# A change to a kernel

A Trainium2 kernel in raw Bass. Each change is traced through the code before it is run; then its result is given, and at the end why.

## The inputs

From the reference program:

~~~python
kernel_name = 'mk_sandwich_d1_jaxref_r4_401f01'
_drawn_inputs = setup_inputs
def setup_inputs(seed: int=0):
    np.random.seed(seed)
    _w = jnp.asarray
    def _L0_attn_setup():
        import jax, jax.numpy as jnp
        import numpy as np
        EMBED_DIM = 256
        NUM_HEADS = 16
        HEAD_DIM = EMBED_DIM // NUM_HEADS
        BATCH = 2
        SEQ = 512
        key = jax.random.key(seed)
        ks = jax.random.split(key, 9)
        f16 = jnp.float16
        def w(k):
            return (jax.random.normal(k, (EMBED_DIM, EMBED_DIM), dtype=jnp.float32) * 0.02).astype(f16)
        def b(k):
            return (jax.random.normal(k, (EMBED_DIM,), dtype=jnp.float32) * 0.02).astype(f16)
        hidden = (jax.random.normal(ks[0], (BATCH, SEQ, EMBED_DIM), dtype=jnp.float32) * 0.5).astype(f16)
        return {'hidden_states': hidden, 'wq': w(ks[1]), 'bq': b(ks[2]), 'wk': w(ks[3]), 'bk': b(ks[4]), 'wv': w(ks[5]), 'bv': b(ks[6]), 'wo': w(ks[7]), 'bo': b(ks[8])}
    _L0_attn_in = _L0_attn_setup()
    def _L0_ffn_setup():
        import jax, jax.numpy as jnp
        import numpy as np
        D, F, E, K = (256, 688, 8, 2)
        key = jax.random.key(seed)
        k0, k1, k2, k3, k4 = jax.random.split(key, 5)
        s = 0.02
        x = jax.random.normal(k0, (2, 128, D), jnp.float32)
        Ws = jax.random.normal(k1, (D, E), jnp.float32) * s
        bs = jnp.zeros((E,), jnp.float32)
        Wg = jax.random.normal(k2, (E, D, F), jnp.float32) * s
        Wu = jax.random.normal(k3, (E, D, F), jnp.float32) * s
        Wd = jax.random.normal(k4, (E, F, D), jnp.float32) * s
        return {'x': x, 'Ws': Ws, 'bs': bs, 'Wg': Wg, 'Wu': Wu, 'Wd': Wd}
    _L0_ffn_in = _L0_ffn_setup()
    _d = {'L0_attn_hidden_states': _L0_attn_in['hidden_states'], 'L0_attn_wq': _L0_attn_in['wq'], 'L0_attn_bq': _L0_attn_in['bq'], 'L0_attn_wk': _L0_attn_in['wk'], 'L0_attn_bk': _L0_attn_in['bk'], 'L0_attn_wv': _L0_attn_in['wv'], 'L0_attn_bv': _L0_attn_in['bv'], 'L0_attn_wo': _L0_attn_in['wo'], 'L0_attn_bo': _L0_attn_in['bo'], 'L0_ffn_Ws': _L0_ffn_in['Ws'], 'L0_ffn_bs': _L0_ffn_in['bs'], 'L0_ffn_Wg': _L0_ffn_in['Wg'], 'L0_ffn_Wu': _L0_ffn_in['Wu'], 'L0_ffn_Wd': _L0_ffn_in['Wd']}
    _x0 = _d['L0_attn_hidden_states']
    _d['L0_attn_hidden_states'] = jax.random.normal(jax.random.fold_in(jax.random.key(seed), 1), (8, 512, 256), dtype=_x0.dtype)
    del _x0
    return _d
def setup_inputs(seed=0):
    import zlib
    import numpy as np
    out = dict(_drawn_inputs(seed))
    spreads = {'L0_ffn_bs': (0.0, 0.1)}
    factors = {}
    for name, (base, spread) in spreads.items():
        noise = np.random.default_rng([zlib.crc32(name.encode()), seed]).standard_normal(out[name].shape)
        drawn = base * np.exp(spread * noise) if base else spread * noise
        out[name] = jnp.asarray(drawn.astype(out[name].dtype))
    for name, factor in factors.items():
        out[name] = (out[name] * factor).astype(out[name].dtype)
    return out
~~~

## The kernel

This version passes the check below. Parts that the changes do not touch are left out, as marked.

~~~python
from contextlib import ExitStack
import concourse.bass as bass
from concourse import mybir
ALU = mybir.AluOpType
ACT = mybir.ActivationFunctionType
AX = mybir.AxisListType
F32 = mybir.dt.float32
F16 = mybir.dt.float16
BF16 = mybir.dt.bfloat16
U32 = mybir.dt.uint32
P = 128
B, T, D = 8, 512, 256
H, HD = 16, 16
KD = D // P
# ... lines 15 to 19 left out
FR = F - (FC - 1) * P
# ... lines 21 to 32 left out
TS = 2 * P
# ... lines 34 to 36 left out
ROWS = E * REGION + (SPARE_TILES + 1) * TS
RESULTS = B * T + (E + SPARE_TILES + 1) * TS
W = D + 4
FIRST_TILE = 4 * G + 2
M_MAX = B * T // TS
WOVEN = G * B - FIRST_TILE
GAP = 7
HOT = 16
EARLY_TILES = WOVEN + GAP
LATER_TILES = TILES - EARLY_TILES
CP = FC // 2
GU_UP = (FC - 1) * P
GU_LAST = 2 * GU_UP
GU = GU_LAST + P // 2 + FR
UP_ROWS = GU - GU_LAST
# ... lines 52 to 75 left out
def build(nc, x, wq, wk, wv, wo, bq, bk, bv, bo, ws, bs, wg, wu, wd, out):
    x1_dram = nc.dram_tensor("x1_rows", [NT * P, D], F16).ap()
    xs_dram = nc.dram_tensor("dispatch_rows", [ROWS, W // 2], F32).ap()
    ys_dram = nc.dram_tensor("expert_rows", [RESULTS, D], F32).ap()
    outer = ExitStack()
    with outer:
# ... lines 82 to 86 left out
        bank = [outer.enter_context(nc.psum_tensor(f"bank{i}", [P, 512], F32)) for i in range(8)]
        keep = {
            "ident": sb(outer, "ident", [P, P], F16),
            "gu": [sb(outer, f"gu_part{i}", [P, E * KD * GU], F16) for i in range(2)],
# ... lines 91 to 104 left out
        attention(nc, sb, sem, spare, bank, keep, x, wq, wk, wv, wo, bq, bk, bv, bo, ws, bs, wg, wu, wd,
                  x1_dram, xs_dram, ys_dram)
        x1_all = sb(outer, "x1_all", [P, NT, D], F16)
        x1_in = sem("x1_in")
        experts(nc, sb, sem, spare, bank, keep, x1_all, x1_in, x1_dram, xs_dram, ys_dram, out)
# ... lines 110 to 115 left out
def scatter_rows(gp, keep, xs_dram, part, parts):
    n = TOP * QT
    for i in range(part * n // parts, (part + 1) * n // parts):
        t, r = i // TOP, i % TOP
        gp.indirect_dma_start(
            out=xs_dram[:, :], in_=keep["rows"][:, t, r, :], in_offset=None,
            out_offset=bass.IndirectOffsetOnAxis(ap=keep["slot"][:, t, r:r + 1], axis=0),
        ).then_inc(keep["scattered"], 16)
def attention(nc, sb, sem, spare, bank, keep, x, wq, wk, wv, wo, bq, bk, bv, bo, ws, bs, wg, wu, wd,
              x1_dram, xs_dram, ys_dram):
# ... lines 126 to 129 left out
    with stack:
# ... lines 131 to 145 left out
        before = sb(stack, "before", [P, P], F16)
# ... lines 147 to 149 left out
        tile_xT = [sb(stack, f"tile_xT{j}", [P, KD, TS], F16) for j in range(2)]
# ... lines 151 to 214 left out
        both = sb(stack, "both", [P, QT, E], F16)
# ... lines 216 to 226 left out
        last_gu = [part[:, (E - 1) * KD * GU:E * KD * GU].rearrange("p (k c) -> p k c", k=KD) for part in keep["gu"]]
# ... lines 228 to 230 left out
        alone += [part[:, :, :].rearrange("p k t -> p (k t)") for part in tile_xT]
        k_alone = [alone[J * g:J * (g + 1)] for g in range(G)]
        S_BANK, ST_BANK = (bank[0], bank[1]), (bank[2], bank[3])
        PV_BANK, Q_BANK, K_BANK, M_BANK = bank[4], bank[5], bank[6], bank[7]
        X_BANK, Y_BANK, C_BANK = K_BANK, M_BANK, Q_BANK
        M16, C16 = M_BANK[:, :].bitcast(F16), C_BANK[:, :].bitcast(F16)
        TILE_XT16 = PV_BANK[:, 0:KD * TS // 2].bitcast(F16)
        spares = pT[:, 0:(SPARE_TILES + 1) * (TS // P) * W].rearrange("p (e t w) -> p e t w", t=TS // P, w=W)
        OUT = PV_BANK[:, :].rearrange("p (t j c) -> p t j c", t=QT, j=J)
# ... lines 240 to 260 left out
        tile_xT_out = sem("tile_xT_out")
        up_mm = sem("tile_up_mm")
# ... lines 263 to 297 left out
        e1_ready = sem("e1_ready")
        slot_ready = sem("slot_ready")
        cut_ready = sem("cut_ready")
        ids_ready = sem("ids_ready")
        spare_ready = sem("spare_ready")
        copy_ready = sem("copy_ready")
        zeros_out = sem("zeros_out")
        dve_chain = sem("dve_chain")
        ws_chain = sem("ws_chain")
        y16_ready = sem("y16_ready")
        alone_zero = sem("alone_zero")
        alone_in = [sem(f"alone_in{g}") for g in range(G)]
        piece_in = [sem(f"piece_in{j}") for j in range(2)]
        hi_ready = sem("hi_ready")
        scaled_ready = sem("scaled_ready")
        pool_low = sem("pool_low")
        dve_low = sem("dve_low")
        LAST = G * B - 1
        EARLY_AT = ({"q": (1, 2), "k": (3, 4), "v": (5,), "max": (6, 7), "attT": (7, 8), "xnT": (10, 11)},
                    {"q": (1, 2), "k": (3, 4), "v": (5,), "max": (6, 7), "y0": (0,), "y1": (2,)},
                    {"q": (1, 2), "k": (3, 4), "v": (5,), "max": (6, 7), "xn2T": (11,)},
                    {"q": (1, 2), "k": (3, 4), "v": (5,), "max": (6, 7), "logits": (1,), "ranks": (8,)})
        TILE_AT = ({"q": (1,), "k": (3,), "v": (5,), "max": (7,), "attT": (9,), "xnT": (11,)},
                   {"y0": (1,), "y1": (3,), "q": (5,), "max": (7,), "k": (9,), "v": (11,)},
                   {"q": (1,), "k": (3,), "v": (5,), "max": (7,), "xn2T": (11,)},
                   {"logits": (1,), "q": (3,), "k": (5,), "max": (7,), "ranks": (9,), "v": (11,)})
        AT_TILE_T = 6
        AT_UP = {2 * c: c for c in range(FC)}
        AT_DOWN, AT_LATE_DOWN = {7: 0, 9: 1, 11: 2}, {1: 3, 3: 4, 5: 5}
        def steps(grp, what):
            return (EARLY_AT if grp < FIRST_TILE else TILE_AT)[grp % G].get(what, ())
        def evicted_at(grp, what):
            if grp >= FIRST_TILE:
                at = grp * NF + steps(grp, what)[-1]
                return at + 1 if what == "v" else at
            return grp * NF + {"q": 3, "k": 5, "v": 7, "max": 8, "attT": 9, "xnT": 11, "y0": 1, "y1": 3, "xn2T": 12}[what]
        def subject(grp, what):
            b = grp // G
            if what in ("q", "k", "v"):
                return grp + 3 if grp + 3 <= LAST else None
            if what == "max":
                return grp + 1 if grp < LAST else None
            if what == "xnT":
                return b + 1 if b < B - 1 else None
            return b - 1 if b else None
        NAMES = ("q", "k", "v", "max", "attT", "xnT", "y0", "y1", "xn2T", "logits", "ranks")
        EVICT_AT = {}
        for grp_ in range(G * B):
            for what_ in NAMES[:9]:
                if steps(grp_, what_) and subject(grp_, what_) is not None:
                    EVICT_AT.setdefault(evicted_at(grp_, what_), []).append((what_, subject(grp_, what_)))
        PLAN_OF = [0] + [1 + n // G for n in range(EARLY_TILES - 1)]
        PLANNED = {p: [n for n in range(EARLY_TILES) if PLAN_OF[n] == p] for p in range(PLAN_OF[-1] + 1)}
        FIRST_PLAN = 3
        NB = CP + 1
        def gap_block(m, n):
            gate_bank, up_bank = S_BANK[(CP * m + min(n, CP - 1)) % 2], ST_BANK[(CP * m + min(n, CP - 1)) % 2]
            if n < CP - 1:
                return slice(0, P), n, slice(0, 2 * TS), gate_bank[:, :], up_bank[:, :]
            if n == CP - 1:
                return slice(0, P), n, slice(0, TS), gate_bank[:, 0:TS], gate_bank[:, TS:2 * TS]
            both = up_bank[:, 0:TS]
            return slice(0, FR), CP - 1, slice(TS, 2 * TS), both[0:FR, :], both[P // 2:P // 2 + FR, :]
        def y_of(n):
            return y_sb if n < WOVEN or (n - WOVEN) % 2 else gap_y if n < EARLY_TILES - 1 else last_early_rows(keep)
        VALUES_AT = {8: (0, 1), 9: (2, 3), 10: (4, 5), 11: (6,)}
        LATE_AT = {0: (7,), 2: (8, 9), 3: (10, 11)}
        AT_TAKE_ATT, AT_TAKE_V = 4, 7
        AT_NEXT_NORM = ((0, 0), (0, 1), (0, 1), (0, 5), (0, 6))
        AT_FINISH = ((1, 4), (1, 5), (1, 6), (1, 7), (2, 1), (2, 2), (2, 3), (2, 4), (2, 5), (2, 6), (2, 9), (2, 10))
        AT_PLAN = ((1, 8), (1, 9), (1, 10), (1, 11))
        AT_ROUTE = ((3, 2), (3, 3), (3, 3), (3, 4), (3, 5), (3, 6))
        AT_SLOTS = ((3, 10), (3, 10), (3, 11), (3, 11))
        AT_SCATTER = ((0, 1), (0, 2), (1, 0), (1, 2))
        HOME = {"q": 0, "max": 0, "k": 1, "y0": 1, "logits": 1, "ranks": 1, "v": 2, "attT": 2, "xnT": 2, "y1": 2,
                "xn2T": 2}
        TAIL_HOME = {"attT": 0, "y0": 1, "y1": 0, "xn2T": 0, "logits": 1, "ranks": 1}
        def uses_of():
            use, count = {}, [0, 0, 0]
            def add(what, of, home):
                use[what, of] = (home, count[home])
                count[home] += 1
            add("xnT", 0, 2)
            for g in range(G - 1):
                for what in ("q", "k", "v"):
                    add(what, g, HOME[what])
            add("max", 0, 0)
            for grp in range(G * B):
                for i in range(NF):
                    for what in NAMES:
                        if steps(grp, what)[:1] == (i,) and subject(grp, what) is not None:
                            add(what, subject(grp, what), HOME[what] if grp < FIRST_TILE else 0)
            early = tuple(count)
            for what in ("attT", "y0", "y1", "xn2T", "logits", "ranks"):
                add(what, B - 1, TAIL_HOME[what])
            return use, early
        USE, EARLY_USES = uses_of()
        MISC = (Q_BANK, K_BANK, M_BANK)
        FILLED, TAKEN = (q_filled, k_filled, m_filled), (q_taken, k_taken, m_taken)
        def wait_filled(eng, key):
            home, n = USE[key]
            eng.wait_ge(FILLED[home], n + 1)
        def wait_taken(eng, key):
            home, n = USE[key]
            eng.wait_ge(TAKEN[home], n + 1)
        def filled(key):
            return FILLED[USE[key][0]]
        def taken(key):
            return TAKEN[USE[key][0]]
        def misc(key):
            return MISC[USE[key][0]]
        PIECES = 3 * E
        EARLY = 5
        HELD = 3 * (E - 1)
        PIECES_OF = [2] * G + [1] * (2 * G) + [0] * G + [2, 1]
        LAST_PIECES = len(PIECES_OF) - 1
        PIECES_AT = {(grp // G, grp % G): tuple(range(EARLY + sum(PIECES_OF[:grp]), EARLY + sum(PIECES_OF[:grp + 1])))
                     for grp in range(G * B)}
        POOLED = tuple(range(EARLY)) + tuple(PIECES_AT[0, g][0] for g in range(G))
        LOW_RANK = [sum((m in POOLED) == (n in POOLED) for m in range(n)) for n in range(PIECES)]
        HIGH_AT = (6, 0, 5, 6)
        LOW_AT = ((8, 9), (2, 3), (7, 8), (8, 9))
        CLEARS = 2 * G
        def stage_of(n):
            which = n % 3
            if which == 1:
                return stage[n % 2][:, :]
            return stage[n % 2][:, 0:KD * F]
        def landed(n):
            return sum(16 * (4 if m % 3 == 1 else 1) for m in range(n % 2, n + 1, 2))
        def places(n, part):
            e, which = n // 3, n % 3
            if which == 1:
                return ((keep["wd"][part][:, e * (FC * D):(e + 1) * (FC * D)], stage_of(n)),)
            dst = keep["gu"][part][:, e * (KD * GU):(e + 1) * (KD * GU)].rearrange("p (k c) -> p k c", k=KD)
            src = stage_of(n).rearrange("p (k f) -> p k f", k=KD)
            at, last_at = (0, GU_LAST) if which == 0 else (GU_UP, GU_LAST + P // 2)
            return ((dst[:, :, at:at + GU_UP], src[:, :, 0:GU_UP]),
                    (dst[:, :, last_at:last_at + FR], src[:, :, GU_UP:F]))
        with nc.Block() as block:
            @block.sync
            def _(sp):
                def load_x(dst, b, signal):
                    sp.dma_start(dst[:, :, :], x_v[b, :, :, :]).then_inc(signal, 16)
                def load_piece(n):
                    e, which, signal = n // 3, n % 3, piece_in[n % 2]
                    if n >= 2:
# ... lines 445 to 456 left out
                def load_tile(n):
# ... lines 458 to 465 left out
                    sp.dma_start(xin[:, :, :], xs_dram[bass.ds(row, TS), :].rearrange("(t p) d -> p t d", p=P)
# ... lines 467 to 531 left out
                sp.dma_start(xs_dram[E * REGION:, :].rearrange("(e p t) w -> p e (t w)", p=P, t=TS // P),
# ... lines 533 to 546 left out
                for e in range(E):
                    row = sp.value_load(fill_u[0:1, e:e + 1], min_val=0, max_val=ROWS - TS)
                    sp.dma_start(xs_dram[bass.ds(row, TS), :].rearrange("(p t) w -> p (t w)", p=P),
# ... lines 550 to 556 left out
                for j in range(2):
                    row = sp.value_load(keep["table"][0:1, 0, j:j + 1], min_val=0, max_val=ROWS - TS)
                    sp.dma_start(first_later_rows(keep, j), xs_dram[bass.ds(row, TS), :].rearrange("(t p) d -> p t d", p=P)
                                 ).then_inc(keep["xin_in"][j], 16)
            @block.gpsimd
            def _(pool):
# ... lines 563 to 581 left out
                ch.link(gp.iota(spare_ids[:, :, :], [[TS, SPARE_TILES + 1], [1, TS // P]],
                                base=B * T + E * TS, channel_multiplier=TS // P, **any_f))
                ch.link(gp.iota(ids[:, :, :], [[P, QT], [0, TOP]], base=0, channel_multiplier=1, **any_f))
                pool.sem_inc(ids_ready, 1)
                for part in keep["gu"]:
                    ch.link(gp.memset(part[:, :].rearrange("p (r c) -> p r c", c=GU)[:, :, GU_LAST + FR:GU_LAST + P // 2],
                                      0.0))
                ch.link(gp.memset(before[:, :], 0.0))
                ch.link(gp.affine_select(out=before[:, :], in_=before[:, :], compare_op=ALU.is_ge, fill=1.0,
                                         base=0, pattern=[[-1, P]], channel_multiplier=1))
                rsqrt(0)
                ch.link(gp.iota(iota8[:, :], [[1, E]], base=0, channel_multiplier=0,
                                allow_small_or_imprecise_dtypes=True))
                ch.link(gp.iota(keep["fill"][:, :], [[REGION, E]], base=0, channel_multiplier=0,
                                allow_small_or_imprecise_dtypes=True))
                ch.link(gp.iota(keep["next"][:, :], [[REGION, E + 1]], base=0, channel_multiplier=0,
                                allow_small_or_imprecise_dtypes=True))
                ch.link(gp.memset(one8[:, :], 1.0))
                ch.link(gp.iota(iota_t[:, :], [[TS, G]], base=TS, channel_multiplier=0, **any_f))
                ch.link(gp.iota(iota_s[:, :], [[1, G]], base=0, channel_multiplier=0, **any_f))
                ch.link(gp.memset(mask[:, :], 0.0))
                diagonal = mask[:, T - P:T]
                ch.link(gp.affine_select(out=diagonal, in_=diagonal, compare_op=ALU.is_ge,
                                         fill=MASK * INV_SCALE, base=0, pattern=[[-1, P]], channel_multiplier=1))
                for g in range(G):
                    last = gp.memset(va[:, g, :, :, HD:HD + 1], 1.0)
                    if g < G - 1:
                        ch.link(last)
                last.then_inc(const_ready, 1)
                def low_part(n):
                    pool.wait_ge(scaled_ready, LOW_RANK[n] + 1)
                    for (dst, src), (high, _) in zip(places(n, 1), places(n, 0)):
                        last = gp.tensor_tensor(dst, src, high, ALU.subtract)
                    last.then_inc(pool_low, 1)
                def cut(grp, c):
                    pool.wait_ge(p_ready, NF * grp + J * (c + 1) + 2)
                    tiles = TILES_OF[c]
                    at = P_COL[tiles[0], 0]
                    banks = pT[:, at:at + J * width(tiles)].rearrange("p (j n) -> p j n", j=J)
                    for kt in tiles:
                        at = P_COL[kt, 0] - P_COL[tiles[0], 0]
                        diagonal = banks[:, :, at:at + P]
                        last = gp.affine_select(out=diagonal, in_=diagonal, compare_op=ALU.is_ge, fill=0.0, base=0,
                                                pattern=[[0, J], [1, P]], channel_multiplier=-1)
                    last.then_inc(cut_ready, 1)
                def take_tile(n):
                    pool.wait_ge(tile_in, 16 * n + 16)
                    if n >= 2:
                        pool.wait_ge(tile_y_ready, n - 1)
                        pool.wait_ge(keep["ys_early"], 32 * (n - 1))
                    gp.tensor_copy(dest[n % 2][:, :], xin[:, :, :].bitcast(U32)[:, :, D // 2])
                    gp.tensor_scalar(share[n % 2][:, :], xin[:, :, D // 2 + 1], 1.0 / (WSCALE * HSCALE), None, ALU.mult
                                     ).then_inc(tile_taken, 1)
                def tile_low(n, m):
                    pool.wait_ge(h1_ready, 4 * n + m + 1)
                    cols = slice(0, 2 * TS) if m < CP - 1 else slice(0, TS)
                    gp.tensor_tensor(h2[:, m, cols], hid[:, m, cols], h1[:, m, cols], ALU.subtract
                                     ).then_inc(h2_ready, 1)
                def store_tile(n):
                    pool.wait_ge(tile_y_ready, n + 1)
                    if n:
                        pool.wait_ge(keep["ys_early"], 32 * n)
                    else:
                        pool.wait_ge(keep["cleared"], 16 * CLEARS)
                    for t in range(TS // P):
                        gp.indirect_dma_start(
                            out=ys_dram[:, :], in_=y_of(n)[:, t, :], in_offset=None,
                            out_offset=bass.IndirectOffsetOnAxis(ap=dest[n % 2][:, t:t + 1], axis=0),
                            compute_op=ALU.add,
                        ).then_inc(keep["ys_early"], 16)
                def batch(b):
                    first, in_last, scattering = b == 0, b == B - 1, b >= 2
                    for g in range(G):
                        for c in range(CUTS):
                            at = (g, c)
                            if at == (0, 0) and not in_last:
                                rsqrt(1 if first else 3 * b - 1)
                            cut(G * b + g, c)
                            n = G * b + g - FIRST_TILE
                            if n >= 0:
                                tile_low(n, c)
                            if n >= 1 and c == 0:
                                store_tile(n - 1)
                            if n >= -1 and c == 1:
                                take_tile(n + 1)
                            if at == (1, 1) and not first:
                                rsqrt(3 * b - (1 if in_last else 0))
                            if at == (2, 0) and not first:
                                rsqrt(3 * b + 1 - (1 if in_last else 0))
                            if first and c == 0:
                                low_part(PIECES_AT[b, g][0])
                            if at in AT_SCATTER and scattering:
                                if at == AT_SCATTER[0]:
                                    pool.wait_ge(slot_ready, b - 1)
                                    pool.wait_ge(copy_ready, b - 1)
                                scatter_rows(gp, keep, xs_dram, AT_SCATTER.index(at), len(AT_SCATTER))
                for n in range(EARLY):
                    low_part(n)
                for b in range(B):
                    batch(b)
                store_tile(WOVEN - 1)
                pool.wait_ge(slot_ready, B - 1)
                pool.wait_ge(copy_ready, B - 1)
                scatter_rows(gp, keep, xs_dram, 0, 2)
                take_tile(WOVEN + 1)
                scatter_rows(gp, keep, xs_dram, 1, 2)
                rsqrt(3 * B - 2)
                store_tile(WOVEN)
                take_tile(WOVEN + 2)
                rsqrt(3 * B - 1)
                store_tile(WOVEN + 1)
                take_tile(WOVEN + 3)
                pool.wait_ge(xn_ready, B)
                wait_filled(pool, ("xnT", B - 1))
                gp.iota(iota_m, [[TS, M_MAX]], base=0, channel_multiplier=0, **any_f).then_inc(later_consts, 1)
                gp.iota(iota_i, [[1, LATER_TILES]], base=0, channel_multiplier=0, **any_f).then_inc(later_consts, 1)
                gp.iota(iota9, [[1, E + 1]], base=0, channel_multiplier=0, **any_f).then_inc(later_consts, 1)
                gp.memset(one9, 1.0).then_inc(later_consts, 1)
                gp.iota(pad_ids, [[TS, E], [1, TS // P]], base=B * T, channel_multiplier=TS // P, **any_f
                        ).then_inc(later_consts, 1)
                store_tile(WOVEN + 2)
                take_tile(WOVEN + 4)
                store_tile(WOVEN + 3)
                take_tile(WOVEN + 5)
                pool.wait_ge(slot_ready, B)
                pool.wait_ge(copy_ready, B)
                scatter_rows(gp, keep, xs_dram, 0, 2)
                store_tile(WOVEN + 4)
                take_tile(WOVEN + 6)
                scatter_rows(gp, keep, xs_dram, 1, 2)
                store_tile(WOVEN + 5)
            @block.scalar
            def _(act):
                sc = nc.scalar
                act.wait_ge(w_in, 16 * 10)
                sc.activation(bq_sb[:, :], bq16[:, :], ACT.Copy).then_inc(bias_ready, 1)
                sc.activation(bk_sb[:, :], bk16[:, :], ACT.Copy).then_inc(bias_ready, 1)
                act.wait_ge(bias_ready, 2)
                def rows_view(key):
                    return (C16 if USE[key][0] == 0 else M16).rearrange("p (k t) -> p k t", k=KD)
                def evict(what, of):
                    key = (what, of)
                    if what == "y0" and of:
                        act.wait_ge(x1_out, 16 * of + 16)
                        act.wait_ge(xn2_ready, of)
                    wait_filled(act, key)
                    if what == "xnT":
                        last = sc.activation(xnT[:, :, :], rows_view(key), ACT.Copy)
                    elif what in ("attT", "xn2T"):
                        last = sc.activation(attT[:, :, :], rows_view(key), ACT.Copy)
                    elif what == "q":
                        last = sc.activation(qT[:, of % G, :], misc(key)[:, :], ACT.Identity,
                                             bias=bq_sb[:, of % G:of % G + 1])
                    elif what == "k":
                        last = sc.activation(kT[:, of % G, :], misc(key)[:, :], ACT.Identity,
                                             bias=bk_sb[:, of % G:of % G + 1])
                    elif what == "v":
                        if of:
                            act.wait_ge(v_out, of)
                        last = sc.activation(v16[:, :, :].rearrange("p t c -> p (t c)"), misc(key)[:, 0:QT * J * HD], ACT.Copy)
                    elif what == "max":
                        last = sc.activation(qT[:, of % G, :], misc(key)[:, :], ACT.Copy)
                    else:
                        half = int(what[1])
                        last = sc.activation(y[:, 2 * half:2 * half + 2, :],
                                             misc(key)[:, :].rearrange("p (t d) -> p t d", t=2), ACT.Copy)
                    last.then_inc(taken(key), 1)
                def high_part(n):
                    if n == HELD:
# ... lines 751 to 759 left out
                def copy_rows(b):
                    act.wait_ge(xn2_ready, b + 1)
                    sc.activation(rows16[:, :, 1, 0:D], xn2, ACT.Copy).then_inc(copy_ready, 1)
                def take_tile_xT(n):
# ... lines 764 to 768 left out
                    sc.activation(tile_xT[n % 2][:, :, :], TILE_XT16.rearrange("p (k t) -> p k t", k=KD), ACT.Copy
# ... lines 770 to 810 left out
                def batch(b, first, in_last):
                    for g in range(G):
                        grp = G * b + g
                        for i, (j, tiles) in enumerate(FILLS):
# ... lines 815 to 822 left out
                            if n >= 0 and i in (4, 8, 10):
                                tile_high(n, (4, 8, 10).index(i))
# ... lines 825 to 877 left out
                for m in range(GAP):
# ... lines 879 to 890 left out
                    if m < GAP - 1:
# ... lines 892 to 901 left out
            def _(dve):
# ... lines 903 to 961 left out
                def take_att(grp, g):
                    dve.wait_ge(pv_mm, NF * (grp + 2))
                    o = PV_BANK[:, :].rearrange("p (t j c) -> p t j c", t=QT, j=J)
# ... lines 965 to 1035 left out
                def slots(b, at):
# ... lines 1037 to 1056 left out
                    elif at == 3:
# ... lines 1058 to 1060 left out
                        v.tensor_copy(keep["rows"][:, :, :, D // 2 + 1], wts[:, :, :]
                                      ).then_inc(slot_ready, 1)
# ... lines 1063 to 1077 left out
                def plan(p, at):
                    fill, following, slots_ = keep["fill"], keep["next"][:, 0:E], len(PLANNED[p])
                    n0 = PLANNED[p][0]
                    if at == 0:
                        wait_taken(dve, ("ranks", p + 1))
                        pch.link(v.tensor_tensor(stock[:, :], fill[:, :], following, ALU.subtract))
# ... lines 1084 to 1091 left out
                    elif at == 2:
                        pch.settle()
                        pch.mark(v.scalar_tensor_tensor(start_row[:, :], start_row[:, :], -float(TS), following,
# ... lines 1095 to 1098 left out
                    elif at == 3:
# ... lines 1100 to 1103 left out
                        pch.mark(v.scalar_tensor_tensor(following, used[:, :], float(TS), following,
# ... lines 1105 to 1223 left out
                def later():
                    fill, following, n_ = keep["fill"], keep["next"], LATER_TILES
                    lch.link(v.tensor_tensor(count, fill[:, :], following[:, 0:E], ALU.subtract))
# ... lines 1227 to 1234 left out
                    lch.mark(v.scalar_tensor_tensor(later_start, later_start, -float(TS), following[:, :],
# ... lines 1236 to 1246 left out
                for m in range(GAP):
# ... lines 1248 to 1278 left out
            def _(pe):
                mm = nc.tensor.matmul
# ... lines 1281 to 1294 left out
                def project(key, weights, halves):
                    if 0 in halves:
                        wait_free(key)
                    for k in halves:
                        last = mm(misc(key)[:, :], weights[:, k, key[1] % G, :], xnT[:, k, :],
# ... lines 1300 to 1302 left out
                def project_v(grp):
                    key, g = ("v", grp), grp % G
                    wait_free(key)
                    for t in range(QT):
                        for k in range(KD):
                            last = mm(misc(key)[:, 64 * t:64 * (t + 1)], xnT[:, k, P * t:P * (t + 1)],
                                      wv_sb[:, k, 64 * g:64 * (g + 1)], start=(k == 0), stop=(k == KD - 1))
                    last.then_inc(filled(key), 1)
                def scores_qk(grp, i):
                    (j, tiles), at, g = S_FILLS[i], 0, grp % G
                    for qt in tiles:
                        n = P * (qt + 1)
                        last = mm(S_BANK[i % 2][:, at:at + n], qT[32 * j:32 * j + 32, g, P * qt:P * (qt + 1)],
# ... lines 1316 to 1318 left out
                def scores_merged(grp, i):
                    (heads, qt), g, target = S_MERGED[i], grp % G, S_BANK[i % 2]
                    n = P * (qt + 1)
                    for m, j in enumerate(heads):
                        mm(target[:, n * m:n * m + n], qT[:, g, P * qt:P * (qt + 1)], k_alone[g][j][:, 0:n],
                           start=m == 0, stop=False)
                    mm(target[:, 0:n * len(heads)].rearrange("p (j n) -> p j n", n=n)[:, :, n - P:n], ident[:, :],
                       mask[:, T - P:T].unsqueeze(1).broadcast_to([P, len(heads), P]), start=False, stop=True
                       ).then_inc(s_mm, 1)
                def scores_kq(grp, i):
# ... lines 1329 to 1332 left out
                    for kt in tiles:
                        n = T - P * kt
                        last = mm(ST_BANK[i % 2][:, at:at + n], keys[rows, P * kt:P * (kt + 1)],
# ... lines 1336 to 1338 left out
                def add_maxima(grp, half):
                    g = grp % G
                    if half == 0:
                        pe.wait_ge(s_max, NF * (grp + 1))
                        wait_free(("max", grp))
                        mm(Q_BANK[:, :], ident[:, :], qT[:, g, :], start=True, stop=False)
                    else:
                        for t in range(QT):
                            last = mm(Q_BANK[:, P * t:P * (t + 1)], nmax[:, g % 2, t, :], ident[:, :],
                                      start=False, stop=(t == QT - 1))
                        last.then_inc(q_filled, 1)
                def values(grp, i):
# ... lines 1351 to 1358 left out
                    for kt in tiles:
                        for qt in range(kt, QT):
                            at = P_COL[kt, j] + P * (qt - kt)
                            last = mm(OUT[:, qt, j, 0:HD + 1], pT[:, at:at + P], va[:, g, kt, j, :],
                                      start=(i == 0 and qt == 0), stop=(i == NF - 1 and qt == QT - 1))
                    last.then_inc(pv_mm, 1)
                def project_out(b, half):
# ... lines 1366 to 1368 left out
                    for t in (2 * half, 2 * half + 1):
                        for k in range(KD):
                            last = mm(misc(key)[:, D * (t % 2):D * (t % 2 + 1)], attT[:, k, P * t:P * (t + 1)],
                                      wo_sb[:, k, :], start=(k == 0), stop=(k == KD - 1))
                    last.then_inc(filled(key), 1)
                def logits(b):
# ... lines 1375 to 1377 left out
                    for t in range(QT):
                        for s in range(3 * KD):
                            last = mm(LOGITS_OF[1 - USE[key][0]][:, t, :], attT[:, s // 3, P * t:P * (t + 1)],
                                      ws_part[:, s // 3, s % 3, :], start=(s == 0), stop=(s == 3 * KD - 1))
                    last.then_inc(filled(key), 1)
                def ranks(b):
# ... lines 1384 to 1386 left out
                    for t in range(QT):
                        for s in range(t + 1):
                            mm(RANKS_OF[1 - USE[key][0]][:, t, :], (before if s == t else ones)[:, :], both[:, s, :],
                               start=(s == 0), stop=(s == t))
                    for s in range(QT):
                        last = mm(TOTAL_OF[1 - USE[key][0]], ones[:, :], both[:, s, :], start=(s == 0), stop=(s == QT - 1))
# ... lines 1393 to 1402 left out
                def tile_up(n, c, col):
# ... lines 1404 to 1413 left out
                    for target, at, width_ in sources:
                        for s in range(2 * KD):
                            k, part = s // 2, s % 2
                            last = mm(target, keep["gu"][part][:, bass.ds(col + (k * GU + at), width_)],
                                      tile_xT[n % 2][:, k, :], start=(s == 0), stop=(s == 2 * KD - 1))
                    last.then_inc(up_mm, 1)
                def tile_down(n, c, col):
# ... lines 1421 to 1426 left out
                    for s, (h, rows, w) in enumerate(products):
# ... lines 1428 to 1431 left out
                        for t in range(TS // P):
                            at = (c % 2) * TS + t * P
                            last = mm(Y_BANK[:, D * t:D * (t + 1)], h[0:rows, c // 2, at:at + P],
                                      keep["wd"][w][0:rows, bass.ds(col + c * D, D)],
# ... lines 1436 to 1443 left out
                def batch(b, first, in_last):
                    for g in range(G):
# ... lines 1446 to 1455 left out
                        for i in range(NF):
# ... lines 1457 to 1468 left out
                            for what in NAMES:
# ... lines 1470 to 1472 left out
                                halves = range(KD) if len(at) == 1 else (at.index(i),)
# ... lines 1474 to 1499 left out
                            if n >= 0 and i in AT_UP:
                                tile_up(n, AT_UP[i], expert[0] * (KD * GU))
# ... lines 1502 to 1530 left out
                    for m in LATE_AT.get(i, ()):
                        values(LAST, m)
                    if i in AT_LATE_DOWN:
                        tile_down(WOVEN - 1, AT_LATE_DOWN[i], expert[0] * (FC * D))
                def gap_ups(m, c, col):
                    k = CP * m + c
                    if c == 0:
                        pe.wait_ge(tile_xT_out, WOVEN + m + 1)
                    if k >= 2:
                        pe.wait_ge(gap_hid, NB * ((k - 2) // CP) + (1, 2, NB)[(k - 2) % CP])
                    elif k == 0:
                        pe.wait_ge(s_max, NF * G * B)
                        pe.wait_ge(p_ready, NF * G * B + 2)
                    gate_bank, up_bank = S_BANK[k % 2], ST_BANK[k % 2]
                    last = None
                    for half in range(2):
                        n, cols = 2 * c + half, slice(TS * half, TS * (half + 1))
                        if half and c == CP - 1:
                            last.then_inc(gap_up, 1)
                        if n < FC - 2:
                            sources = ((gate_bank[:, cols], n * P, P), (up_bank[:, cols], GU_UP + n * P, P))
                        elif n == FC - 2:
                            sources = ((gate_bank[:, 0:TS], n * P, P), (gate_bank[:, TS:2 * TS], GU_UP + n * P, P))
                        else:
                            sources = ((up_bank[0:UP_ROWS, 0:TS], GU_LAST, UP_ROWS),)
                        for target, at, width_ in sources:
                            for s in range(2 * KD):
                                kd, part = s // 2, s % 2
                                last = mm(target, keep["gu"][part][:, bass.ds(col + (kd * GU + at), width_)],
                                          tile_xT[(WOVEN + m) % 2][:, kd, :], start=(s == 0), stop=(s == 2 * KD - 1))
                    last.then_inc(gap_up, 1)
                def gap_downs(m, col):
                    pe.wait_ge(tile_y_ready, WOVEN + m)
                    for c in range(FC):
                        if c % 2 == 0:
                            pe.wait_ge(gap_h1, NB * m + c // 2 + 1)
                        if c == FC - 1:
                            pe.wait_ge(gap_h1, NB * m + NB)
                        products = ((h1, P, 0), (h1, P, 1), (h2, P, 0)) if c < FC - 1 else ((h1, FR, 1), (h1, P // 2 + FR, 0))
                        for s, (h, rows, w) in enumerate(products):
                            if c % 2 == 0 and s == 2:
                                pe.wait_ge(gap_h2, NB * m + c // 2 + 1)
                            if c == FC - 1 and s == 1:
                                pe.wait_ge(gap_h2, NB * m + NB)
                            for t in range(TS // P):
                                at = (c % 2) * TS + t * P
                                last = mm(Y_BANK[:, D * t:D * (t + 1)], h[0:rows, c // 2, at:at + P],
                                          keep["wd"][w][0:rows, bass.ds(col + c * D, D)],
                                          start=(c == 0 and s == 0 and t == 0),
                                          stop=(c == FC - 1 and s == 1 and t == TS // P - 1))
                    last.then_inc(gap_down, 1)
                following = expert_of(WOVEN)
                for m in range(GAP):
                    now = following
                    gap_ups(m, 0, now * (KD * GU))
                    if m == 0:
                        pe.wait_ge(att_out, G * B)
                        transpose4(("attT", B - 1), att, range(KD))
                    if m == 3:
                        pe.wait_ge(xn2_ready, B)
                        transpose4(("xn2T", B - 1), xn2, range(KD))
                    gap_ups(m, 1, now * (KD * GU))
                    if m == 4:
                        ranks(B - 1)
                    gap_ups(m, 2, now * (KD * GU))
                    if m < GAP - 1:
                        tile_transpose(WOVEN + m + 1)
                        following = expert_of(WOVEN + m + 1)
                    if m == 0:
                        pe.wait_ge(hid_ready, FC * WOVEN)
                        for half in range(2):
                            project_out(B - 1, half)
                    if m == 3:
                        logits(B - 1)
                    gap_downs(m, now * (FC * D))
def experts(nc, sb, sem, spare, bank, keep, x1_all, x1_in, x1_dram, xs_dram, ys_dram, out):
    NTILE = LATER_TILES
    PAIRS = (NTILE - 1) // 2
    UNROLL = 4
    TAIL = [(i // 2, i % 2) for i in range(2 * PAIRS, NTILE)]
    TT = TS // P
    N = NT // TT
    PAIR = 2
    ys_v = ys_dram[0:B * T, :].rearrange("(i t p) d -> i p t d", t=TT, p=P)
    out_v = out.rearrange("b (h t p) d -> (b h) p t d", t=TT, p=P)
    ident, gu_part, wd_part = keep["ident"], keep["gu"], keep["wd"]
    stack = ExitStack()
    with stack:
        table, table_ready = keep["table"], keep["table_ready"]
        xin = [first_later_rows(keep, j) for j in range(2)]
        xin16 = [rows.bitcast(F16) for rows in xin]
        dest = [sb(stack, f"dest{j}", [P, TT], U32) for j in range(2)]
        share = [sb(stack, f"share{j}", [P, TT], F32) for j in range(2)]
        xT = [sb(stack, f"xT{j}", [P, KD, TS], F16) for j in range(2)]
        act_g = sb(stack, "act_g", [P, CP, 2 * TS], F32)
        hid = sb(stack, "hid", [P, CP, 2 * TS], F32)
        h1 = sb(stack, "h1", [P, CP, 2 * TS], F16)
        h2 = sb(stack, "h2", [P, CP, 2 * TS], F16)
        y_sb = [sb(stack, f"y_sb{j}", [P, TT, D], F32) for j in range(2)]
        ys = gu_part[0][:, 0:2 * N * TT * D].bitcast(F32).rearrange("p (n t d) -> p n t d", n=N, t=TT)
        stats = sb(stack, "stats3", [P, N, TT, 6], F32)
        mv = sb(stack, "mv3", [P, N, TT, 2], F32)
        std = sb(stack, "std3", [P, N, TT], F32)
        rstd = sb(stack, "rstd3", [P, N, TT], F32)
        shift = sb(stack, "shift", [P, N, TT], F32)
        eps = sb(stack, "eps", [P, 1], F32)
        first_root = sb(stack, "first_root", [P, 1], F32)
        G_BANK, U_BANK, Y_BANK = bank[0:3], bank[3:6], bank[6:8]
        XT16 = G_BANK[0][:, 0:KD * TS // 2].bitcast(F16)
        cleared = sem("cleared_rows")
        xin_in = keep["xin_in"]
        xT_mm = sem("xT_mm")
        xT_ready = sem("xT_ready")
        up_mm = sem("up_mm")
        silu_ready = sem("silu_ready")
        hid_ready = sem("hid_ready")
        h1_ready = sem("h1_ready")
        h2_ready = sem("h2_ready")
        down_mm = sem("down_mm")
        y_ready = sem("y_ready")
        taken = sem("taken")
        ys_out = [sem(f"ys_out{j}") for j in range(2)]
        ys_in = [sem(f"ys_in{n}") for n in range(N)]
        eps_ready = sem("eps_ready")
        stats_ready = sem("stats_ready")
        var_ready = sem("var_ready3")
        std_ready = sem("std_ready3")
        inverse_ready = sem("inverse_ready")
        shift_ready = sem("shift_ready")
        nrm_ready = sem("nrm_ready")
        fin = sem("fin")
        stored = sem("stored")
        def block_of(n):
            if n < CP - 1:
                return slice(0, P), n, slice(0, 2 * TS), G_BANK[n][:, :], U_BANK[n][:, :]
            c = CP - 1
            if n == c:
                return slice(0, P), c, slice(0, TS), G_BANK[c][:, 0:TS], G_BANK[c][:, TS:2 * TS]
            both = U_BANK[c][:, 0:TS]
            return slice(0, FR), c, slice(TS, 2 * TS), both[0:FR, :], both[P // 2:P // 2 + FR, :]
        NB = CP + 1
        def rows_of(dram, row):
            return dram[bass.ds(row, TS), :].rearrange("(t p) d -> p t d", p=P)
        with nc.Block() as block:
            @block.sync
            def _(sp):
                def load(h, j):
                    row = sp.value_load(table[0:1, 0, bass.ds(2 * h + j, 1)], min_val=0, max_val=ROWS - TS)
                    sp.dma_start(xin[j][:, :, :], rows_of(xs_dram, row)).then_inc(xin_in[j], 16)
# ... lines 1680 to 1698 left out
            def _(pool):
# ... lines 1700 to 1703 left out
                for t in range(TT):
                    gp.indirect_dma_start(
                        out=ys_dram[:, :], in_=last_early_rows(keep)[:, t, :], in_offset=None,
                        out_offset=bass.IndirectOffsetOnAxis(ap=keep["dest"][n % 2][:, t:t + 1], axis=0),
# ... lines 1708 to 1710 left out
                def store(h, j, first=False):
# ... lines 1712 to 1714 left out
                    for t in range(TT):
                        gp.indirect_dma_start(
                            out=ys_dram[:, :], in_=y_sb[j][:, t, :], in_offset=None,
                            out_offset=bass.IndirectOffsetOnAxis(ap=dest[j][:, t:t + 1], axis=0),
# ... lines 1719 to 1860 left out
            def _(pe):
                mm = nc.tensor.matmul
# ... lines 1863 to 1869 left out
                def up(i, j, c, col):
                    last = None
                    for half in range(2):
# ... lines 1873 to 1879 left out
                        else:
                            sources = ((U_BANK[c][:, 0:TS], GU_LAST, GU - GU_LAST),)
                        for dst, at, width in sources:
                            for s in range(2 * KD):
                                k, part = s // 2, s % 2
                                last = mm(dst[0:width, :], gu_part[part][:, bass.ds(col + (k * GU + at), width)],
                                          xT[j][:, k, :], start=(s == 0), stop=(s == 2 * KD - 1))
                    last.then_inc(up_mm, 1)
                def expert_of(i):
                    return pe.value_load(table[0:1, 1, bass.ds(i, 1)], min_val=0, max_val=E - 1)
                def down(i, col, is_last):
                    following = None
                    for c in range(FC):
                        if c == FC - 2 and not is_last:
                            following = expert_of(i + 1)
# ... lines 1895 to 1900 left out
                        for s, (h, rows, w) in enumerate(full if c < FC - 1 else last_chunk):
                            for t in range(TT):
# ... lines 1903 to 1907 left out
                                last = mm(Y_BANK[t][:, 0:D], h[0:rows, c // 2, at:at + P],
                                          wd_part[w][0:rows, bass.ds(col + c * D, D)],
                                          start=(c == 0 and s == 0), stop=(c == FC - 1 and s == 1))
                    last.then_inc(down_mm, 1)
                    return following
                def tile(h, j, is_last, expert):
                    i = 2 * h + j
                    col_gu, col_d = expert * (KD * GU), expert * (FC * D)
# ... lines 1916 to 1968 left out
~~~

## The check

Each version is built for the chip and then run in the instruction-level simulator with its race detector on. The run must end, and the outputs must be finite and agree with the reference within bounds. A version can fail by a data race, a semaphore race, a deadlock, NaN or inf, wrong values, a read of memory that it has not written, or a refusal by the build. The simulator fills memory that was never written with NaN and refuses most reads of bytes that still belong to an earlier tile.

## Change 1, to the kernel above

~~~diff
--- before.py
+++ after.py
@@ -1602,7 +1602,13 @@
                             project_out(B - 1, half)
                     if m == 3:
                         logits(B - 1)
+                    if m < GAP - 1:
+                        nc_ = following * (KD * GU)
+                        pre = [keep["gu"][q % 2][:, bass.ds(nc_ + (q // 2 * GU), P)] for q in range(4)]
                     gap_downs(m, now * (FC * D))
+                    if m < GAP - 1:
+                        for q in range(4):
+                            mm(PV_BANK[:, 0:TS], pre[q], tile_xT[0][:, 0, :], start=True, stop=True)
 def experts(nc, sb, sem, spare, bank, keep, x1_all, x1_in, x1_dram, xs_dram, ys_dram, out):
     NTILE = LATER_TILES
     PAIRS = (NTILE - 1) // 2
~~~

### Trace

1. There is one hunk, in the PE stream of the attention block, inside `for m in range(GAP)`.
   - Before `gap_downs`, for m = 0..5, `nc_ = following * (KD * GU)` and four slices `pre[q]` of `keep["gu"]` are formed.
   - After `gap_downs`, for the same m, four matmuls write `PV_BANK[:, 0:TS]`, with stationary `pre[q]` and moving `tile_xT[0][:, 0, :]`. They add no wait and no increment.

2. Shapes. TS = 256 and P = 128. `pre[q]` is 128 partitions by 128 columns of F16, at k = q // 2 in part q % 2. The moving operand is [128, 256] F16 and the output is [128, 256] F32, or 1 KiB of a 2 KiB bank. Stationary and moving operands lie in SBUF and the output in PSUM, so all are legal. `following` comes from `expert_of(WOVEN + m + 1)` under the same `m < GAP - 1` condition, so it exists. `nc_ + GU + P` stays inside expert `following`'s KD * GU columns.

3. Who wrote the weights? All experts' high and low pieces are used by the woven tiles and by `gap_ups`. The added slices start at column 0 of each k block, which `gap_ups(m+1, 0)` reads anyway. That closes the read of `gu` during the gap. The later alias `ys` over `gu_part[0]` belongs to the next block, beyond several further PE matmuls.

4. Does the write destroy a live accumulation? `Y_BANK` is bank 7 and PV_BANK is bank 4, so the down sum is untouched. The last attention output was in PV_BANK, but at m = 0 `pe.wait_ge(att_out, G * B)` comes first. Each added matmul has `start=True`, which clears bits only in bank 4. No open group sits there, so arithmetic on the PE side closes.

5. Who else uses bank 4 in the gap? `TILE_XT16 = PV_BANK[:, 0:KD * TS // 2].bitcast(F16)` covers F32 columns 0:256, exactly the added output. `tile_transpose(WOVEN + m + 1)` fills it before `gap_downs(m)`. ACT empties it with `sc.activation(tile_xT[n % 2][:, :, :], TILE_XT16...)`, whose completion the consumer observes through `tile_xT_out`.

6. Trip m = 0. With G = 4, WOVEN = 32 - 18 = 14. PE transposes tile 15 into bank 4, then runs `gap_downs(0)`, then the added matmuls overwrite bank 4. Does anything make PE wait for ACT's copy of tile 15? The printed wait is `pe.wait_ge(tile_xT_out, WOVEN + m + 1)` in `gap_ups(m, 0, ...)`. For tile 15 that is value 16, at m = 1, after the added matmuls. At m = 0 the wait was for 15, covering tile 14 only.

7. Could waits inside `gap_downs(0)` cover it? They are `tile_y_ready` at 14, `gap_h1` up to NB = 4, and `gap_h2` up to 4. None is incremented by the copy. They could cover it only if ACT issues `take_tile_xT(15)` ahead of an instruction on which the last `gap_h1` or `gap_h2` depends. ACT's gap loop body is left out, so this indirect order is undecided.

8. Trip m = 1. The copy of tile 16 writes `tile_xT[0]`, while the added matmuls read `tile_xT[0][:, 0, :]`. Again the wait for 17 is only in `gap_ups(2, 0)`. So odd trips add an SBUF read beside a write to the bank hazard. Trips m = 3 and m = 5 repeat it. On even trips slot 0 holds the current tile, already waited for, and its next overwrite follows a later PE transpose, so the SBUF half closes there.

9. What would an overlap mean? The Trainium skill's page on PSUM says a TensorE write and a ScalarE read of one bank and quadrant at once raise a collision and the read may return wrong data. An overwrite before the copy would also feed tile n + 1 with products instead of transposed rows. PE order alone does not order ACT.

10. After the added matmuls, the next `tile_transpose` overwrites bank 4 on the same engine. That page states matmuls complete in program order, so the added results are dead. At m = 6 nothing is added, and the next block's use of bank 4 begins with PE writes.

11. Weighing: shapes, weights and accumulation groups close. The open place is bank 4 and `tile_xT[0]` against ACT's tile copy: the only printed wait for that copy sits after the added matmuls. An indirect order through `gap_h1` remains possible in left-out lines. The forecast is a data race at the first such trip, with real doubt.

Verdict before the run: it fails with a data race (chance of passing: 42 in 100).

### Result

The version failed with a data race.

~~~text
PsumBankConflict: PSUM bank conflict (core 0): PE WRITE(bank4) and the earlier Activation READ(bank4) both use PSUM bank 4, partitions 0-31, and nothing orders them: the earlier instruction is Activation instruction #806 and engine PE is only synchronized with Activation instructions through #805.
Prior Instruction I-4075 : ACT Activation wait:S[tile_up_mm]>=84 out=[dt.float16@tile_xT1_set:[[512, 128], [1, 512]]] in=[dt.float16@bank4_set:[[1024, 128], [1, 512]], 0, 1, 0] func=ActivationFunctionType.Copy  update:S[tile_xT_out]++1
Current Instruction I-17071 :  PE Matmult out=[dt.float32@bank4_set:[[512, 128], [1, 256]]] in=[dt.float16@tile_xT0_set:[[512, 128], [1, 256]], dt.float16@gu_part0_set:R[PE_tmp_17069][[22272, 128], [1, 128]]] start_tensor_calc=True stop_tensor_calc=True tile_size=(128, 128) tile_position=(0, 0) 
~~~

## Trying a fix

Step 6 found it: ACT I-4075 (#806) copies tile 15 from bank 4 to `tile_xT1`, while added PE I-17071 writes bank 4 at m = 0. PE covers ACT only through #805. The repair needs `tile_xT_out` at `WOVEN + m + 2` first, also closing step 8's odd trips.

~~~diff
--- before.py
+++ after.py
@@ -1608,4 +1608,5 @@
                     gap_downs(m, now * (FC * D))
                     if m < GAP - 1:
+                        pe.wait_ge(tile_xT_out, WOVEN + m + 2)
                         for q in range(4):
                             mm(PV_BANK[:, 0:TS], pre[q], tile_xT[0][:, 0, :], start=True, stop=True)
~~~

The added wait orders the four writes after the copy out of bank 4, and on odd trips after the write of `tile_xT[0]`. Its counts run from 16 to 21, each the value `gap_ups(m + 1, 0, ...)` already awaits with no PE increment between, so no deadlock is added. Later copies into slot 0 need a later PE transpose. The remaining risk is a left-out user of bank 4, which is small. Chance of passing: 93 in 100.

The patched version passed the check.

The pass confirms the cause and that waits at 16 to 21 end. The patched version was not run on a chip. It cures the bank conflict, and the same line covers step 8's copies into `tile_xT[0]`. It keeps all four matmuls and gives up only their overlap with ACT's copy, adding no wait that `gap_ups(m + 1, 0, ...)` lacks. That later copies into slot 0 need a later transpose rests on left-out lines.

## Why change 1 failed

The deciding rule is that two engines using one PSUM bank in the same 32-partition quadrant need an order between them. The Trainium skill's PSUM page says that a TensorE write meeting a ScalarE read in one bank and quadrant collides. Before the change, the wait in `gap_ups(m + 1, 0, ...)` stood ahead of PE's next printed gap write to bank 4. A chip is therefore exposed, if timing brings them together; not run.

The trace in hindsight. Step 6 decided it.

Step 7 left open, over ACT's left-out gap loop, whether `gap_h1` or `gap_h2` ordered the copy. The message settles this for the first trip: PE was synchronized only through the ACT instruction before the copy.

Step 10 says "the next `tile_transpose` overwrites bank 4". That is false after m = 5: at m = 6 `if m < GAP - 1` is false, so no gap transpose follows. The added results are still dead.

Step 8's second hazard, the copy of tile 16, 18 or 20 into `tile_xT[0]` beside the added read at m = 1, 3 or 5, was not reached in the failing run. The patched version keeps those reads and places them after the wait for that copy.

To carry over. When a matmul is added into a PSUM bank and quadrant that another engine has yet to read, check that PE is already ordered after that read, by a wait on it or through another wait that follows it; a wait for the previous tile's copy does not cover it.
